# Row-scan phase: product order per output half, a double-buffered scaled row, and the residual subtraction split between GpSimd and VectorE

A Trainium2 kernel in raw Bass, reviewed for correctness before it was run.

## The reference

~~~python
import numpy as np
import jax
import jax.numpy as jnp
def _softmax(x, axis=-1):
    return jax.nn.softmax(x, axis=axis)
def _gelu(x):
    return jax.nn.gelu(x, approximate=True)
def _silu(x):
    return jax.nn.silu(x)
def _sigmoid(x):
    return jax.nn.sigmoid(x)
def _layernorm(x, axis=-1, eps=1e-05):
    m = jnp.mean(x, axis=axis, keepdims=True)
    v = jnp.var(x, axis=axis, keepdims=True)
    return (x - m) / jnp.sqrt(v + eps)
def _scatter_add(tgt, idx, src, axis=0):
    return tgt.at[idx].add(src)
def _segment_sum(src, seg, n):
    return jax.ops.segment_sum(src, seg, n)
kernel_name = 'mk_metaformer_d2_conv_nchw2048_r4_70dbf0'
def setup_inputs(seed: int=0):
    np.random.seed(seed)
    _w = jnp.asarray
    def _rec_inputs():
        import jax
        import jax.numpy as jnp
        _gk = jax.random.key(seed)
        x = -0.000125 + 0.9999 * jax.random.normal(jax.random.fold_in(_gk, 1), (4, 512, 16, 16), jnp.float32)
        return x
    x = _rec_inputs()
    def _L0_conv_setup():
        import jax, jax.numpy as jnp
        import numpy as np
        C = 512
        RED = 8
        D = C // RED
        key = jax.random.key(seed)
        ks = jax.random.split(key, 8)
        n, h, w = (4, 16, 16)
        x = jax.random.normal(ks[0], (n, C, h, w), dtype=jnp.float32)
        w1 = jax.random.normal(ks[1], (D, C), dtype=jnp.float32) * 0.02
        b1 = jnp.zeros((D,), dtype=jnp.float32)
        w2 = jax.random.normal(ks[2], (D, C), dtype=jnp.float32) * 0.02
        b2 = jnp.zeros((D,), dtype=jnp.float32)
        w3 = jax.random.normal(ks[3], (C, C), dtype=jnp.float32) * 0.02
        b3 = jnp.zeros((C,), dtype=jnp.float32)
        alpha = jnp.zeros((1,), dtype=jnp.float32)
        return {'x': x, 'w1': w1, 'b1': b1, 'w2': w2, 'b2': b2, 'w3': w3, 'b3': b3, 'alpha': alpha}
    _L0_conv_all = _L0_conv_setup()
    _L0_conv_in = {k: v for k, v in _L0_conv_all.items() if k in ('w1', 'b1', 'w2', 'b2', 'w3', 'b3', 'alpha')}
    del _L0_conv_all
    def _L0_ffn_setup():
        import jax, jax.numpy as jnp
        import numpy as np
        TOP_K = 4
        EPS = 1e-06
        def _rmsnorm(x, w):
            var = jnp.mean(x * x, axis=-1, keepdims=True)
            return x * jax.lax.rsqrt(var + EPS) * w
        key = jax.random.key(seed)
        ks = jax.random.split(key, 8)
        B, S, H, E, I, IS = (32, 1, 512, 16, 1024, 1024)
        s = 0.02
        return {'hidden_states': jax.random.normal(ks[0], (B, S, H), jnp.float32), 'ln_weight': jnp.ones((H,), jnp.float32), 'router_weight': jax.random.normal(ks[1], (H, E), jnp.float32) * s, 'gate_up_proj': jax.random.normal(ks[2], (E, H, 2 * I), jnp.float32) * s, 'down_proj': jax.random.normal(ks[3], (E, I, H), jnp.float32) * s, 'shared_gate_w': jax.random.normal(ks[4], (H, IS), jnp.float32) * s, 'shared_up_w': jax.random.normal(ks[5], (H, IS), jnp.float32) * s, 'shared_down_w': jax.random.normal(ks[6], (IS, H), jnp.float32) * s}
    _L0_ffn_all = _L0_ffn_setup()
    _L0_ffn_in = {k: v for k, v in _L0_ffn_all.items() if k in ('ln_weight', 'router_weight', 'gate_up_proj', 'down_proj', 'shared_gate_w', 'shared_up_w', 'shared_down_w')}
    del _L0_ffn_all
    def _L1_conv_setup():
        import jax, jax.numpy as jnp
        import numpy as np
        N, C, H, WD = (4, 512, 48, 24)
        KH = 9
        key = jax.random.key(seed)
        k1, k2, k3 = jax.random.split(key, 3)
        fea = jax.random.normal(k1, (N, C, H, WD), dtype=jnp.float32)
        W = jax.random.normal(k2, (C, C, KH, 1), dtype=jnp.float32) * 0.01
        b = jax.random.normal(k3, (C,), dtype=jnp.float32) * 0.01
        return {'fea': fea, 'W': W, 'b': b}
    _L1_conv_all = _L1_conv_setup()
    _L1_conv_in = {k: v for k, v in _L1_conv_all.items() if k in ('W', 'b')}
    del _L1_conv_all
    def _L1_ffn_setup():
        import jax, jax.numpy as jnp
        import numpy as np
        EPS = 1e-05
        def _rmsnorm(x, eps=1e-06):
            return x * jax.lax.rsqrt(jnp.mean(x * x, axis=-1, keepdims=True) + eps)
        def _act_quant(x):
            scale = 127.0 / jnp.clip(jnp.max(jnp.abs(x), axis=-1, keepdims=True), EPS)
            return jnp.clip(jnp.round(x * scale), -32, 127) / scale
        def _weight_quant(w):
            scale = 1.0 / jnp.clip(jnp.mean(jnp.abs(w)), EPS)
            return jnp.clip(jnp.round(w * scale), -1, 1) / scale
        def _ste(a, q):
            return a + jax.lax.stop_gradient(q - a)
        def _bitlinear(x, w):
            xn = _rmsnorm(x)
            xq = _ste(xn, _act_quant(xn))
            wq = _ste(w, _weight_quant(w))
            return jnp.einsum('bsd,hd->bsh', xq, wq)
        key = jax.random.key(seed)
        k_x, k1, k2, k3 = jax.random.split(key, 4)
        B, S, D, H = (4, 1024, 512, 1408)
        return {'x': jax.random.normal(k_x, (B, S, D), dtype=jnp.float32), 'w1': jax.random.normal(k1, (H, D), dtype=jnp.float32) * 0.02, 'w2': jax.random.normal(k2, (H, D), dtype=jnp.float32) * 0.02, 'w3': jax.random.normal(k3, (D, H), dtype=jnp.float32) * 0.02}
    _L1_ffn_all = _L1_ffn_setup()
    _L1_ffn_in = {k: v for k, v in _L1_ffn_all.items() if k in ('w1', 'w2', 'w3')}
    del _L1_ffn_all
    return {'x': x, 'L0_conv_w1': _L0_conv_in['w1'], 'L0_conv_b1': _L0_conv_in['b1'], 'L0_conv_w2': _L0_conv_in['w2'], 'L0_conv_b2': _L0_conv_in['b2'], 'L0_conv_w3': _L0_conv_in['w3'], 'L0_conv_b3': _L0_conv_in['b3'], 'L0_conv_alpha': _L0_conv_in['alpha'], 'L0_ffn_ln_weight': _L0_ffn_in['ln_weight'], 'L0_ffn_router_weight': _L0_ffn_in['router_weight'], 'L0_ffn_gate_up_proj': _L0_ffn_in['gate_up_proj'], 'L0_ffn_down_proj': _L0_ffn_in['down_proj'], 'L0_ffn_shared_gate_w': _L0_ffn_in['shared_gate_w'], 'L0_ffn_shared_up_w': _L0_ffn_in['shared_up_w'], 'L0_ffn_shared_down_w': _L0_ffn_in['shared_down_w'], 'L1_conv_W': _L1_conv_in['W'], 'L1_conv_b': _L1_conv_in['b'], 'L1_ffn_w1': _L1_ffn_in['w1'], 'L1_ffn_w2': _L1_ffn_in['w2'], 'L1_ffn_w3': _L1_ffn_in['w3']}
def reference(x, L0_conv_w1, L0_conv_b1, L0_conv_w2, L0_conv_b2, L0_conv_w3, L0_conv_b3, L0_conv_alpha, L0_ffn_ln_weight, L0_ffn_router_weight, L0_ffn_gate_up_proj, L0_ffn_down_proj, L0_ffn_shared_gate_w, L0_ffn_shared_up_w, L0_ffn_shared_down_w, L1_conv_W, L1_conv_b, L1_ffn_w1, L1_ffn_w2, L1_ffn_w3):
    import jax
    import jax.numpy as jnp
    def _L0_conv_ref(x, w1, b1, w2, b2, w3, b3, alpha):
        import jax, jax.numpy as jnp
        import numpy as np
        C = 512
        RED = 8
        D = C // RED
        n, c, h, w = x.shape
        hw = h * w
        xf = x.reshape(n, c, hw)
        e1 = jax.nn.relu(jnp.einsum('dc,ncp->ndp', w1, xf) + b1[None, :, None])
        e2 = jax.nn.relu(jnp.einsum('dc,ncp->ndp', w2, xf) + b2[None, :, None])
        assembly = jax.nn.relu(jnp.einsum('oc,ncp->nop', w3, xf) + b3[None, :, None])
        scores = jnp.einsum('ndi,ndj->nij', e1, e2)
        attn = jax.nn.softmax(scores, axis=-1)
        out = jnp.einsum('ncj,nij->nci', xf, attn)
        y = alpha[0] * out + assembly
        return y.reshape(n, c, h, w)
    def _L0_ffn_ref(hidden_states, ln_weight, router_weight, gate_up_proj, down_proj, shared_gate_w, shared_up_w, shared_down_w):
        import jax, jax.numpy as jnp
        import numpy as np
        TOP_K = 4
        EPS = 1e-06
        def _rmsnorm(x, w):
            var = jnp.mean(x * x, axis=-1, keepdims=True)
            return x * jax.lax.rsqrt(var + EPS) * w
        B, S, H = hidden_states.shape
        E = router_weight.shape[1]
        x = _rmsnorm(hidden_states, ln_weight).reshape(-1, H)
        T = x.shape[0]
        logits = x @ router_weight
        probs = jax.nn.softmax(logits, axis=-1)
        top_vals, top_idx = jax.lax.top_k(probs, TOP_K)
        aff = jnp.zeros((T, E), x.dtype).at[jnp.arange(T)[:, None], top_idx].set(top_vals)
        gu = jnp.einsum('th,ehi->eti', x, gate_up_proj)
        gate, up = jnp.split(gu, 2, axis=-1)
        h = jax.nn.silu(gate) * up
        expert_out = jnp.einsum('eti,eih->eth', h, down_proj)
        routed = jnp.einsum('te,eth->th', aff, expert_out)
        sh = jax.nn.silu(x @ shared_gate_w) * (x @ shared_up_w)
        shared = sh @ shared_down_w
        return (routed + shared).reshape(B, S, H)
    def _L1_conv_ref(fea, W, b):
        import jax, jax.numpy as jnp
        import numpy as np
        N, C, H, WD = (4, 512, 48, 24)
        KH = 9
        kh = W.shape[2]
        Wm = W[:, :, (kh - 1) // 2, 0]
        bb = b[None, :, None]
        def step(carry, x):
            new = jax.nn.relu(jnp.einsum('oc,ncw->now', Wm, carry) + bb) + x
            return (new, new)
        xs = jnp.moveaxis(fea, 2, 0)
        _, ys = jax.lax.scan(step, xs[0], xs[1:])
        down = jnp.concatenate([xs[:1], ys], axis=0)
        _, ys2 = jax.lax.scan(step, down[-1], down[:-1], reverse=True)
        stack = jnp.concatenate([ys2, down[-1:]], axis=0)
        return jnp.moveaxis(stack, 0, 2)
    def _L1_ffn_ref(x, w1, w2, w3):
        import jax, jax.numpy as jnp
        import numpy as np
        EPS = 1e-05
        def _rmsnorm(x, eps=1e-06):
            return x * jax.lax.rsqrt(jnp.mean(x * x, axis=-1, keepdims=True) + eps)
        def _act_quant(x):
            scale = 127.0 / jnp.clip(jnp.max(jnp.abs(x), axis=-1, keepdims=True), EPS)
            return jnp.clip(jnp.round(x * scale), -32, 127) / scale
        def _weight_quant(w):
            scale = 1.0 / jnp.clip(jnp.mean(jnp.abs(w)), EPS)
            return jnp.clip(jnp.round(w * scale), -1, 1) / scale
        def _ste(a, q):
            return a + jax.lax.stop_gradient(q - a)
        def _bitlinear(x, w):
            xn = _rmsnorm(x)
            xq = _ste(xn, _act_quant(xn))
            wq = _ste(w, _weight_quant(w))
            return jnp.einsum('bsd,hd->bsh', xq, wq)
        gate = jax.nn.silu(_bitlinear(x, w1))
        up = _bitlinear(x, w2)
        return _bitlinear(gate * up, w3)
    def _gn(v, G=32, eps=1e-05):
        B_, C_, H_, W_ = v.shape
        g = v.reshape(B_, G, C_ // G, H_, W_)
        m = jnp.mean(g, axis=(2, 3, 4), keepdims=True)
        s = jnp.var(g, axis=(2, 3, 4), keepdims=True)
        return ((g - m) / jnp.sqrt(s + eps)).reshape(v.shape)
    def _ln_c(v, eps=1e-06):
        m = jnp.mean(v, axis=1, keepdims=True)
        s = jnp.var(v, axis=1, keepdims=True)
        return (v - m) / jnp.sqrt(s + eps)
    def _ln_t(v, eps=1e-05):
        m = jnp.mean(v, axis=-1, keepdims=True)
        s = jnp.var(v, axis=-1, keepdims=True)
        return (v - m) / jnp.sqrt(s + eps)
    def _to_tokens(v):
        B_, C_, H_, W_ = v.shape
        return v.reshape(B_, C_, H_ * W_).transpose(0, 2, 1)
    def _from_tokens(t, like):
        B_, C_, H_, W_ = like.shape
        return t.transpose(0, 2, 1).reshape(B_, C_, H_, W_)
    x = x + _L0_conv_ref(_ln_c(x), L0_conv_w1, L0_conv_b1, L0_conv_w2, L0_conv_b2, L0_conv_w3, L0_conv_b3, L0_conv_alpha)
    t = _to_tokens(x)
    t = t + _L0_ffn_ref(_ln_t(t), L0_ffn_ln_weight, L0_ffn_router_weight, L0_ffn_gate_up_proj, L0_ffn_down_proj, L0_ffn_shared_gate_w, L0_ffn_shared_up_w, L0_ffn_shared_down_w)
    x = _from_tokens(t, x)
    x = x + _L1_conv_ref(_ln_c(x), L1_conv_W, L1_conv_b)
    t = _to_tokens(x)
    t = t + _L1_ffn_ref(_ln_t(t), L1_ffn_w1, L1_ffn_w2, L1_ffn_w3)
    x = _from_tokens(t, x)
    return x
_drawn_inputs = setup_inputs
def setup_inputs(seed=0):
    import zlib
    import numpy as np
    out = dict(_drawn_inputs(seed))
    spreads = {'L0_conv_b1': (0.0, 0.1),
     'L0_conv_b2': (0.0, 0.1),
     'L0_conv_b3': (0.0, 0.1),
     'L0_ffn_ln_weight': (1.0, 0.6)}
    factors = {'L0_ffn_router_weight': 3.97,
     'L0_ffn_gate_up_proj': 3.501,
     'L0_ffn_down_proj': 3.503,
     'L1_conv_b': 29.413}
    for name, (base, spread) in spreads.items():
        noise = np.random.default_rng([zlib.crc32(name.encode()), seed]).standard_normal(out[name].shape)
        drawn = base * np.exp(spread * noise) if base else spread * noise
        out[name] = jnp.asarray(drawn.astype(out[name].dtype))
    for name, factor in factors.items():
        out[name] = (out[name] * factor).astype(out[name].dtype)
    return out
~~~

## The kernel before

This version passed the check below.

Parts that the change does not touch are left out, as marked.

~~~python
from contextlib import ExitStack
import numpy as np
import concourse.bass as bass
from concourse import mybir
from concourse.alu_op_type import AluOpType as ALU
FP32 = mybir.dt.float32
F32R = mybir.dt.float32r
BF16 = mybir.dt.bfloat16
U32 = mybir.dt.uint32
F16 = mybir.dt.float16
F8 = mybir.dt.float8e4
ACT = mybir.ActivationFunctionType
AX = mybir.AxisListType
P = 128
BATCH, C, IMH, IMW = 4, 512, 16, 16
SP = IMH * IMW
TOK = BATCH * SP
NT = TOK // P
KC = C // P
D = 64
EXPERTS, TOPK = 16, 4
FF = 1024
CAP = 320
MAX_ROUNDS = -(-TOK // CAP)
ROUND_SLOTS = EXPERTS * CAP
SLOTS = -(-(MAX_ROUNDS * EXPERTS + 1) * CAP // P) * P
NARROW = 2 * P
W1, W3 = 1408, 1408 // P
ROUND = 12582912.0
QEPS = 1e-5
LN_C_EPS, LN_T_EPS, RMS_EPS = 1e-6, 1e-5, 1e-6
BOTH_SCALE, BOTH_EPS = 1.0 + RMS_EPS, LN_T_EPS * RMS_EPS
GROUP = 4
ABS_PARTS = 4
ABS_TILES = 4
FH = FF // P
PIECE = 2048
PIECES = 6
RING = 3
HALF = TOK // 2
DOWN_K = 4
LOW_SCALE = 256.0
BACK_RING = 8
# ... lines 44 to 51 left out
RSQRT_SEED = 1597463007.0
# ... lines 53 to 62 left out
def attention_and_routing(nc, io, keep):
    ctx = ExitStack()
    with ctx:
        def sb(name, shape, dt=FP32):
            return ctx.enter_context(nc.sbuf_tensor(name, shape, dt))
        def bank(name):
            return ctx.enter_context(nc.psum_tensor(name, [P, 512], FP32))
        def sem(name):
            return ctx.enter_context(nc.semaphore(name))
# ... lines 72 to 181 left out
        FIRST, REST = range(GROUP), range(GROUP, NT)
# ... lines 183 to 205 left out
        def _(pool):
# ... lines 207 to 214 left out
            pool.iota(expert_ids[:, :], pattern=[[1, EXPERTS]], base=0, channel_multiplier=0,
                      allow_small_or_imprecise_dtypes=True).then_inc(const_ready, 1)
            pool.iota(base[:, :], pattern=[[CAP, EXPERTS]], base=0, channel_multiplier=0,
                      allow_small_or_imprecise_dtypes=True).then_inc(const_ready, 1)
            pool.iota(token_ids[:, :], pattern=[[P, NT]], base=0, channel_multiplier=1).then_inc(const_ready, 1)
            pool.dma_start(io["slot_token"].rearrange("(p a) o -> p (a o)", p=P), zero_list[:, :]).then_inc(zeroed, 16)
            pool.wait_ge(abs_added, 1)
            nc.gpsimd.partition_all_reduce(abs_all[:, :], abs_sum[:, :], P, bass.bass_isa.ReduceOp.add).then_inc(abs_summed, 1)
            pool.wait_ge(scale_ready, 1)
            for i in range(2):
# ... lines 225 to 309 left out
        def _(pe):
# ... lines 311 to 337 left out
            def score(s):
# ... lines 339 to 342 left out
                nc.tensor.matmul(ps[:, 0:SP], e12[:, n % 2, 0, i * P:(i + 1) * P], e12[:, n % 2, 1, :],
                                 start=True, stop=True).then_inc(scored, 1)
            def assemble(s):
                if s >= 2:
# ... lines 347 to 421 left out
            nc.tensor.matmul(ps[:, P:2 * P], ones[:, :], mask[:, :, :].rearrange("p t e -> p (t e)"),
                             start=True, stop=True).then_inc(counted, 1)
        @block.vector
        def _(dve):
# ... lines 426 to 429 left out
            def settle():
                dve.wait_ge(dve_step, steps[0])
            def link(ins):
                step(ins)
                settle()
            V = nc.vector
            def normalise(tiles):
# ... lines 437 to 445 left out
                for t in tiles:
                    V.tensor_scalar(xn_tm[:, t, :], x_tm[:, t, :], mv[:, t, 0:1], rstd[:, t:t + 1],
                                    ALU.subtract, ALU.mult).then_inc(xn_ready, 1)
            def row_max(s):
                dve.wait_ge(scored, s + 1)
                V.tensor_reduce(nmax[:, s:s + 1], ps[:, 0:SP], AX.X, ALU.max,
                                negate=True).then_inc(max_ready, 1)
            def add_assembly(s):
                dve.wait_ge(w3_summed, s + 1)
# ... lines 455 to 492 left out
            for s in range(NT):
# ... lines 494 to 506 left out
                if s == GROUP + 1:
                    dve.wait_ge(scale_ready, 1)
                    link(V.tensor_scalar(weights[:, 2, :], weights[:, 2, :], w_scale[:, 2:3], ROUND, ALU.mult, ALU.add))
                if s == GROUP + 2:
                    cut_weights(2)
# ... lines 512 to 523 left out
            best = top[:, :, 0:1]
            V.tensor_tensor(elog[:, :, :], logits[:, :, :], best.to_broadcast([P, NT, EXPERTS]), ALU.subtract).then_inc(shifted_ready, 1)
            V.tensor_tensor(etop[:, :, :], top[:, :, 0:TOPK], best.to_broadcast([P, NT, TOPK]), ALU.subtract).then_inc(shifted_ready, 1)
            settle()
            link(V.tensor_copy(top_at_f[:, :, :], top_at[:, :, 0:TOPK]))
# ... lines 529 to 576 left out
def experts(nc, io, keep):
    ctx = ExitStack()
    with ctx:
        def sb(name, shape, dt=FP32):
            return ctx.enter_context(nc.sbuf_tensor(name, shape, dt))
        def bank(name):
            return ctx.enter_context(nc.psum_tensor(name, [P, 512], FP32))
        def sem(name):
            return ctx.enter_context(nc.semaphore(name))
# ... lines 586 to 601 left out
        conv, bias = got[:, 0:KC, :], got[0:1, KC, :]
        conv_hi, conv_lo = keep["conv_hi"], keep["conv_lo"]
        bias_hi, bias_lo = keep["bias_hi"], keep["bias_lo"]
        mv, rstd = keep["scan_mv"], keep["scan_rstd"]
# ... lines 606 to 631 left out
        got_in = [sem(f"got_in{j}") for j in range(BACK_RING)]
        added = sem("added")
        conv_in = sem("conv_in")
        conv_hi_ready = sem("conv_hi_ready")
        dve_step = sem("dve_step2")
        block = ctx.enter_context(nc.Block())
        ROUTED = tiles_of(CAP)
        SHARED = tiles_of(HALF)
        FIRST_HALVES = [(j, part) for j in range(2) for part in range(2)]
# ... lines 641 to 645 left out
        def _(sp):
# ... lines 647 to 651 left out
            def pieces(U, gate, up, down, first, last):
                for j in range(first, last):
                    if j < 4:
                        load(U, j, gate_up_piece(raw[j % RING], j, gate, up))
                    else:
                        v = down_view(raw[j % RING])
                        k = (j - 4) * DOWN_K
# ... lines 659 to 666 left out
            with sp.Fori(0, n) as r:
                with sp.Fori(0, EXPERTS) as e:
                    gu = io["gate_up"][bass.ds(e, 1), :, :].rearrange("o (k p) f -> p (o k) f", p=P)
                    dn = io["down"][bass.ds(e, 1), :, :].rearrange("o (k p) c -> p (o k) c", p=P)
                    pieces(r * EXPERTS + e + 1, gu[:, :, 0:FF], gu[:, :, FF:2 * FF], dn, 0, PIECES)
            last = n * EXPERTS + 1
# ... lines 673 to 675 left out
            pieces(last, *shared, RING, PIECES)
        @block.gpsimd
        def _(pool):
            def gather(u):
                pool.wait_ge(rows_turned, (u + 1) * KC)
                base = u * CAP
                ids = io["slot_token"]
                pool.dma_start(slot_ids[:, 0:2], ids[bass.ds(base, 2 * P), :]
                               .rearrange("(p j) o -> p (j o)", p=P)).then_inc(ids_in, 16)
                pool.dma_start(slot_ids[0:CAP - 2 * P, 2:3], ids[bass.ds(base + 2 * P, CAP - 2 * P), :]).then_inc(ids_in, 16)
                pool.wait_ge(ids_in, u * 32 + 32)
                pool.nop(nofuse=True)
                for j, w in enumerate(ROUTED):
                    pool.indirect_dma_start(
                        out=rows[0:w, j, :], out_offset=None, in_=io["tokens"],
                        in_offset=bass.IndirectOffsetOnAxis(ap=slot_ids[0:w, j:j + 1], axis=0)).then_inc(rows_in, 16)
            def store(u):
                pool.wait_ge(y_taken, u + 2)
                base = u * CAP
                pool.dma_start(io["slot_y"][bass.ds(base, 2 * P), :].rearrange("(p j) c -> p j c", p=P),
                               y_sb[:, 0:2, :]).then_inc(y_out, 16)
                pool.dma_start(io["slot_y"][bass.ds(base + 2 * P, CAP - 2 * P), :],
                               y_sb[0:CAP - 2 * P, 2, :]).then_inc(y_out, 16)
                pool.wait_ge(y_out, u * 32 + 32)
                pool.sem_inc(y_free, 1)
            def bring_back(source):
                for i in range(NT * TOPK):
                    k, t = divmod(i, NT)
                    if i >= BACK_RING:
                        pool.wait_ge(added, i - BACK_RING + 1)
                    pool.indirect_dma_start(
                        out=got[:, i % BACK_RING, :], out_offset=None, in_=source,
                        in_offset=bass.IndirectOffsetOnAxis(ap=slots[:, t, k:k + 1], axis=0)).then_inc(got_in[i % BACK_RING], 16)
            for t in range(NT):
                for k in range(TOPK):
                    pool.indirect_dma_start(
                        out=io["slot_token"], out_offset=bass.IndirectOffsetOnAxis(ap=slots[:, t, k:k + 1], axis=0),
                        in_=token_ids[:, t:t + 1], in_offset=None).then_inc(listed, 16)
            pool.sem_inc(y_free, 1)
# ... lines 715 to 720 left out
            pool.wait_ge(rows_in, n * (EXPERTS * 48) + 48)
            pool.nop(nofuse=True)
            with pool.If(n < 2):
                bring_back(io["slot_y"][0:ROUND_SLOTS, :])
# ... lines 725 to 727 left out
        def _(act):
            S = nc.scalar
            def hi(U, j, part):
# ... lines 731 to 735 left out
                elif j == 2:
                    act.wait_ge(y_summed, U)
                else:
                    act.wait_ge(gu_summed, U * FH + 2 * (j - 2))
                c = slice(part * PIECE // 2, (part + 1) * PIECE // 2)
                S.copy(w_hi[:, j % RING, c], raw[j % RING][:, c]).then_inc(hi_ready, 1)
            def hidden(U, m, n):
# ... lines 743 to 766 left out
            act.wait_ge(conv_in, 32)
            S.copy(conv_hi[:, :, :], conv).then_inc(conv_hi_ready, 1)
            S.copy(bias_hi[:, :], bias).then_inc(conv_hi_ready, 1)
            turn(1, CAP)
# ... lines 771 to 783 left out
        def _(dve):
            V = nc.vector
# ... lines 786 to 793 left out
            def lo(U, j, part):
                dve.wait_ge(hi_ready, U * (2 * PIECES) + (2 * j + part + 1))
                c = slice(part * PIECE // 2, (part + 1) * PIECE // 2)
                V.tensor_tensor(w_lo[:, j % RING, c], raw[j % RING][:, c], w_hi[:, j % RING, c].bitcast(FP32),
                                ALU.subtract).then_inc(split_ready, 1)
            def hidden(U, m, n):
                dve.wait_ge(silu_ready, U * FH + m + 1)
# ... lines 801 to 803 left out
                V.tensor_tensor(h_lo[:, m, 0:n], hid[:, m % 2, 0:n], h_hi[:, m, 0:n].bitcast(FP32),
                                ALU.subtract).then_inc(h_ready, 1)
            def turn(i, n):
                for k in range(KC):
                    dve.wait_ge(x_hi_ready, i * KC + k + 1)
                    V.tensor_tensor(x_lo[:, k, 0:n], turn_ps[k][:, 0:n], x_hi[:, k, 0:n].bitcast(FP32),
                                    ALU.subtract).then_inc(x_lo_ready, 1)
            def add_shared():
                dve.wait_ge(y_summed, 1)
# ... lines 813 to 821 left out
            def add_back(i):
                k, t = divmod(i, NT)
                dve.wait_ge(got_in[i % BACK_RING], 16 * (i // BACK_RING + 1))
                if k:
                    dve.wait_ge(added, i - NT + 1)
                V.scalar_tensor_tensor(x_tm[:, t, :], got[:, i % BACK_RING, :], aff[:, t, k:k + 1], x_tm[:, t, :],
                                       ALU.mult, ALU.add).then_inc(added, 1)
            def beside_last(m):
                for i in range(3 * (m - 1), 3 * m):
# ... lines 831 to 834 left out
            for j, part in FIRST_HALVES:
                if (j, part) == (1, 0):
                    turn(0, HALF)
                lo(0, j, part)
            unit(0, HALF, lambda m: None)
            dve.wait_ge(conv_hi_ready, 2)
            link(V.tensor_tensor(conv, conv, conv_hi[:, :, :], ALU.subtract))
            link(V.tensor_tensor(bias, bias, bias_hi[:, :], ALU.subtract))
            V.tensor_scalar(conv_lo[:, :, :], conv, LOW_SCALE, None, ALU.mult)
            V.tensor_scalar(bias_lo[:, :], bias, LOW_SCALE, None, ALU.mult)
            turn(1, CAP)
            for j, part in FIRST_HALVES:
# ... lines 847 to 849 left out
            with dve.Fori(0, n * EXPERTS) as u:
                unit(u + 1, CAP, lambda m: None)
                turn(u + 2, CAP)
                for j, part in FIRST_HALVES:
# ... lines 854 to 857 left out
            for i in range(3 * (FH - 1), NT * TOPK):
                add_back(i)
            dve.wait_ge(added, NT * TOPK)
            for t in range(len(SHARED)):
                step(V.bn_stats(st[:, t, :], x_tm[:, t, :]))
# ... lines 863 to 873 left out
        def _(pe):
            T = nc.tensor
# ... lines 876 to 880 left out
            def three(out, hi_a, lo_a, hi_b, lo_b, first, last):
                T.matmul(out, hi_a, hi_b, start=first, stop=False)
                T.matmul(out, hi_a, lo_b, start=False, stop=False)
                return T.matmul(out, lo_a, hi_b, start=False, stop=last)
            def unit(U, tiles, next_rows):
                n = sum(tiles)
                for j in range(4):
                    pe.wait_ge(split_ready, U * (2 * PIECES) + 2 * (j + 1 + RING))
                    hi_w, lo_w = gu_view(w_hi[:, j % RING, :]), gu_view(w_lo[:, j % RING, :])
                    for i in range(2):
                        m = 2 * j + i
                        pe.wait_ge(hid_ready, U * FH + m + 1)
                        for g, ps in enumerate((gate_ps[i], up_ps[i])):
                            for k in range(KC):
                                c = slice(i * P, (i + 1) * P)
                                mm = three(ps[:, 0:n], hi_w[:, k, g, c], lo_w[:, k, g, c], x_hi[:, k, 0:n], x_lo[:, k, 0:n],
                                           k == 0, k == KC - 1)
                        mm.then_inc(gu_summed, 1)
                for d in range(2):
                    j = 4 + d
                    pe.wait_ge(split_ready, U * (2 * PIECES) + 2 * (j + 1 + RING))
                    if d == 0 and not (isinstance(U, int) and U == 0):
                        pe.wait_ge(y_taken, U)
                    hi_w, lo_w = down_view(w_hi[:, j % RING, :]), down_view(w_lo[:, j % RING, :])
                    steps = [(k, i) for k in range(DOWN_K) for i in range(len(tiles))]
                    if d == 1 and not next_rows:
                        steps = [(k, i) for i in range(len(tiles)) for k in range(DOWN_K)]
                        pe.wait_ge(h_ready, U * FH + FH)
                    for k, i in steps:
                        m, w = d * DOWN_K + k, tiles[i]
                        c = slice(i * P, i * P + w)
                        if i == 0 and (d == 0 or next_rows):
                            pe.wait_ge(h_ready, U * FH + m + 1)
                        mm = three(y_ps[i][0:w, :], h_hi[:, m, c], h_lo[:, m, c], hi_w[:, k, :], lo_w[:, k, :],
                                   m == 0, m == FH - 1)
                        if k == DOWN_K - 1 and d == 1 and not next_rows:
                            mm.then_inc(y_summed, 1)
                    if d == 0:
                        mm.then_inc(half_summed, 1)
                        pe.wait_ge(h_ready, U * FH + FH)
                        if next_rows:
                            pe.wait_ge(*next_rows)
                            turn(ROUTED)
                    elif next_rows:
                        mm.then_inc(y_summed, 1)
            turn(SHARED)
            pe.wait_ge(x_lo_ready, KC)
            unit(0, SHARED, (rows_in, 16 * len(ROUTED)))
            n = rounds_of(pe)
            with pe.Fori(0, n * EXPERTS) as u:
                pe.wait_ge(x_lo_ready, (u + 2) * KC)
                few = pe.value_load(narrow[0:1, bass.ds(u, 1)], min_val=0, max_val=1)
                next_rows = (rows_in, (u + 2) * (16 * len(ROUTED)))
                with pe.If(few > 0):
                    unit(u + 1, tiles_of(NARROW), next_rows)
                with pe.Else():
                    unit(u + 1, ROUTED, next_rows)
            last = n * EXPERTS + 1
            pe.wait_ge(x_lo_ready, (last + 1) * KC)
            pe.wait_ge(shared_in, 16)
            turn(SHARED)
            pe.wait_ge(x_lo_ready, (last + 2) * KC)
            unit(last, SHARED, None)
SIDE = BATCH * IMW
def scan(nc, io, keep):
    ctx = ExitStack()
    with ctx:
        def sb(name, shape, dt=FP32):
            return ctx.enter_context(nc.sbuf_tensor(name, shape, dt))
        def bank(name):
            return ctx.enter_context(nc.psum_tensor(name, [P, 512], FP32))
        def sem(name):
            return ctx.enter_context(nc.semaphore(name))
        x_tm, ident, state = keep["x_tm"], keep["ident"], keep["state"]
        conv_hi, conv_lo = keep["conv_hi"], keep["conv_lo"]
        bias_hi, bias_lo = keep["bias_hi"], keep["bias_lo"]
        mv, rstd = keep["scan_mv"], keep["scan_rstd"]
        ones_row = sb("ones_row", [1, SIDE], F16)
        low_row = sb("low_row", [1, SIDE], F16)
        row_hi = sb("row_hi", [P, KC, SIDE], F16)
        row_hi_low = sb("row_hi_low", [P, KC, SIDE], F16)
        row_lo = sb("row_lo", [P, KC, SIDE], F16)
        xc = sb("xc", [P, NT, C])
        step_ps = [[bank(f"step_ps{a}{b}") for b in range(2)] for a in range(2)]
        turn_ps = [bank(f"turn2_ps{a}") for a in range(4)]
        ones_ready = sem("ones_ready")
        xc_ready = sem("xc_ready")
        xc_turned = sem("xc_turned")
        state_ready = sem("state_ready")
        stepped = sem("stepped")
        hi_made = sem("hi_made")
        hi_low_made = sem("hi_low_made")
        lo_made = sem("lo_made")
        added = sem("row_added")
        block = ctx.enter_context(nc.Block())
        def steps(eng, one):
            with eng.Fori(0, (IMH - 2) // 2) as i:
                one(2 * i, 2 * i + 1, 0)
                one(2 * i + 1, 2 * i + 2, 1)
            one(IMH - 2, IMH - 1, 0)
            one(IMH - 1, IMH - 2, 1)
            with eng.Fori(0, (IMH - 2) // 2) as i:
                one(2 * i + IMH, IMH - 3 - 2 * i, 0)
                one(2 * i + IMH + 1, IMH - 4 - 2 * i, 1)
        @block.gpsimd
        def _(pool):
            pool.memset(ones_row[:, :], 1.0).then_inc(ones_ready, 1)
            pool.memset(low_row[:, :], 1.0 / LOW_SCALE).then_inc(ones_ready, 1)
        @block.scalar
        def _(act):
            S = nc.scalar
            for t in range(NT):
                n, h = t // 2, (t % 2) * IMH // 2
                act.wait_ge(xc_turned, t + 1)
                S.copy(state[:, h:h + IMH // 2, :, n, :].rearrange("p h k w -> p k h w"),
                       turn_ps[t % 4][:, :].rearrange("p (k h w) -> p k h w", k=KC, w=IMW)).then_inc(state_ready, 1)
            def low(s):
                for g in range(2):
                    k = slice(2 * g, 2 * g + 2)
                    act.wait_ge(hi_made, 2 * s + g + 3)
                    act.nop(nofuse=True)
                    S.mul(row_hi_low[:, k, :], row_hi[:, k, :], 1.0 / LOW_SCALE).then_inc(hi_low_made, 1)
            low(-1)
            steps(act, lambda s, new, parity: low(s))
        @block.tensor
        def _(pe):
            T = nc.tensor
            for t in range(NT):
                pe.wait_ge(xc_ready, t + 1)
                if t >= 4:
                    pe.wait_ge(state_ready, t - 3)
                for k in range(KC):
                    mm = T.transpose(turn_ps[t % 4][:, k * P:(k + 1) * P], xc[:, t, k * P:(k + 1) * P], ident[:, :])
                mm.then_inc(xc_turned, 1)
            pe.wait_ge(ones_ready, 2)
            def one(s, new, parity):
                def out(m):
                    return step_ps[parity][m // 2][:, (m % 2) * SIDE:(m % 2 + 1) * SIDE]
                def products(weights, row, k, m, **flags):
                    return T.matmul(out(m), weights[:, k, m * P:(m + 1) * P], row[:, k, :], skip_group_check=True,
                                    start=False, **flags)
                pe.wait_ge(added, 2 * s + 1)
                for m in range(KC):
                    T.matmul(out(m), bias_hi[:, m * P:(m + 1) * P], ones_row[:, :], start=(m % 2 == 0), stop=False,
                             skip_group_check=True)
                    T.matmul(out(m), bias_lo[:, m * P:(m + 1) * P], low_row[:, :], start=False, stop=False,
                             skip_group_check=True)
                for g in range(2):
                    pe.wait_ge(hi_made, 2 * s + g + 1)
                    for k in (2 * g, 2 * g + 1):
                        for m in range(KC):
                            products(conv_hi, row_hi, k, m, stop=False)
                for g in range(2):
                    pe.wait_ge(hi_low_made, 2 * s + g + 1)
                    for k in (2 * g, 2 * g + 1):
                        for m in range(KC):
                            products(conv_lo, row_hi_low, k, m, stop=False)
                pe.wait_ge(lo_made, 2 * s + 1)
                for k in (0, 1):
                    for m in range(KC):
                        products(conv_hi, row_lo, k, m, stop=False)
                pe.wait_ge(lo_made, 2 * s + 2)
                for g in range(2):
                    for m in (2 * g, 2 * g + 1):
                        for k in (2, 3):
                            mm = products(conv_hi, row_lo, k, m, stop=(k == 3))
                    mm.then_inc(stepped, 1)
            steps(pe, one)
        @block.vector
        def _(dve):
            V = nc.vector
            dve.sem_inc(added, 3)
            def centre(t):
                V.tensor_scalar(xc[:, t, :], x_tm[:, t, :], mv[:, t, 0:1], rstd[:, t:t + 1],
                                ALU.subtract, ALU.mult).then_inc(xc_ready, 1)
            for t in range(NT):
                centre(t)
            dve.wait_ge(state_ready, NT)
            def chunks(new, g):
                k = slice(2 * g, 2 * g + 2)
                row = state[:, new, k, :, :].rearrange("p k n w -> p k (n w)") if isinstance(new, int) else \
                    state[:, bass.ds(new, 1), k, :, :].rearrange("p o k n w -> p (o k) (n w)")
                return k, row
            for g in range(2):
                k, row = chunks(0, g)
                V.tensor_copy(row_hi[:, k, :], row).then_inc(hi_made, 1)
                dve.wait_ge(hi_made, g + 1)
                V.tensor_tensor(row_lo[:, k, :], row, row_hi[:, k, :], ALU.subtract).then_inc(lo_made, 1)
            def one(s, new, parity):
                def add(g, out):
                    k, row = chunks(new, g)
                    return V.scalar_tensor_tensor(out if out is not None else row,
                                                  step_ps[parity][g][:, 0:2 * SIDE].rearrange("p (k c) -> p k c", k=2),
                                                  0.0, row, ALU.max, ALU.add)
                for g in range(2):
                    k, row = chunks(new, g)
                    dve.wait_ge(stepped, 2 * s + g + 1)
                    dve.wait_ge(hi_low_made, 2 * s + g + 1)
                    dve.nop(nofuse=True)
                    add(g, row_hi[:, k, :]).then_inc(hi_made, 1)
                for g in range(2):
                    k, row = chunks(new, g)
                    dve.wait_ge(hi_made, 2 * s + 4)
                    dve.nop(nofuse=True)
                    add(g, None).then_inc(added, 1)
                for g in range(2):
                    k, row = chunks(new, g)
                    dve.wait_ge(added, 2 * s + g + 4)
                    dve.nop(nofuse=True)
                    V.tensor_tensor(row_lo[:, k, :], row, row_hi[:, k, :], ALU.subtract).then_inc(lo_made, 1)
            steps(dve, one)
def ternary_ffn(nc, io, keep):
    ctx = ExitStack()
    with ctx:
        def sb(name, shape, dt=FP32):
            return ctx.enter_context(nc.sbuf_tensor(name, shape, dt))
        def bank(name):
            return ctx.enter_context(nc.psum_tensor(name, [P, 512], FP32))
        def sem(name):
            return ctx.enter_context(nc.semaphore(name))
        x_tm, ident, state = keep["x_tm"], keep["ident"], keep["state"]
        ternary, inv_ws = keep["ternary"], keep["inv_ws"]
        ident_b = sb("ident_b", [P, P], BF16)
        st = sb("st3", [P, NT, 6])
        mv = sb("mv3", [P, NT, 2])
        stat = sb("stat", [P, 16, NT])
        scratch = sb("scratch3", [P, 2 * NT])
        z = sb("z3", [P, NT, C])
        q = sb("q", [P, NT, C], BF16)
        q_cm = sb("q_cm", [P, NT, KC, P], BF16)
        silu = sb("silu", [P, 2, 512])
        h = sb("h", [P, 4, W1])
        hsq = sb("hsq", [P, W1])
        hq = sb("hq", [P, 4, W1], BF16)
        h_cm = sb("h_cm", [P, 2, W3, P], BF16)
        stack = sb("stack", [P, NT, KC, P])
        out_cm = sb("out_cm", [P, KC, TOK])
        gu_ps = [bank("g0"), bank("u0"), bank("g1"), bank("u1")]
        ht_ps = [bank("ht0"), bank("ht1")]
        x_ps = bank("x_ps")
        y_ps = bank("y3_ps")
        ident_ready = sem("ident_ready")
        stack_ready = sem("stack_ready")
        stack_turned = sem("stack_turned")
        x3_ready = sem("x3_ready")
        rstd_ready = sem("rstd_ready")
        z_ready = [sem("z_even_ready"), sem("z_odd_ready")]
        q_scale_ready = sem("q_scale_ready")
        zr_ready = [sem("zr_act_ready"), sem("zr_pool_ready")]
        q_ready = sem("q_ready")
        q_turned = sem("q_turned")
        q_cm_ready = sem("q_cm_ready")
        gu_summed = sem("gu3_summed")
        silu_ready = sem("silu3_ready")
        h_ready = sem("h3_ready")
# ... lines 1136 to 1148 left out
        PARTS = [(0, 512), (512, 512), (1024, 384)]
# ... lines 1150 to 1152 left out
        RSTD, SHIFT, ZMAX, Q, INV_Q, G_SCALE, U_SCALE, HSS, HRMS, HMAX, HA, HQ, Y_SCALE = range(13)
        HALF_TILES = NT // 2
        ACT_ZR, POOL_ZR = [0, 2], [1, 3, 4, 5, 6, 7]
        QUANT_AFTER = {0: (4, 5), 1: (6, 7)}
        TURN_AFTER = {0: (2, 3), 1: (4, 5), 2: (6, 7)}
        def col(i, t):
            return stat[:, i, t:t + 1]
        def cols(i, t0, t1):
            return stat[:, i, t0:t1]
        def half(ps, n=512):
            return ps[:, :].bitcast(BF16)[:, 0:n]
        def scale_and_round(eng, engine, t, done):
# ... lines 1165 to 1167 left out
        def _(sp):
# ... lines 1169 to 1172 left out
            sp.wait_ge(out_sent, 16 * BATCH)
        @block.gpsimd
        def _(pool):
            pool.wait_ge(rstd_ready, 1)
            for t in range(1, NT, 2):
                nc.gpsimd.tensor_scalar(z[:, t, :], x_tm[:, t, :], col(RSTD, t), col(SHIFT, t),
                                        ALU.mult, ALU.add).then_inc(z_ready[1], 1)
            for t in POOL_ZR:
                scale_and_round(pool, nc.gpsimd, t, zr_ready[1])
        @block.scalar
        def _(act):
            S = nc.scalar
            for t in range(NT):
                n, row = t // 2, (t % 2) * IMH // 2
                S.copy(stack[:, t, :, :].rearrange("p k (h w) -> p k h w", w=IMW),
                       state[:, row:row + IMH // 2, :, n, :].rearrange("p h k w -> p k h w")).then_inc(stack_ready, 1)
            S.copy(ident_b[:, :], ident[:, :]).then_inc(ident_ready, 1)
            act.wait_ge(rstd_ready, 1)
# ... lines 1191 to 1196 left out
            def q_copy(t):
                act.wait_ge(q_turned, t + 1)
                S.copy(q_cm[:, t, :, :], half(ht_ps[t % 2]).rearrange("p (k m) -> p k m", k=KC)).then_inc(q_cm_ready, 1)
            def square(t):
                act.wait_ge(h_ready, 3 * t + 3)
# ... lines 1202 to 1207 left out
            def h_copy(t):
                act.wait_ge(h_turned, t + 1)
                if t >= 2:
                    act.wait_ge(y_summed, t - 1)
                S.copy(h_cm[:, t % 2, 0:8, :], half(ht_ps[0], 1024).rearrange("p (k m) -> p k m", k=8)).then_inc(h_cm_ready, 1)
                S.copy(h_cm[:, t % 2, 8:W3, :], half(ht_ps[1], 384).rearrange("p (k m) -> p k m", k=3)).then_inc(h_cm_ready, 1)
            def out_copy(t):
                act.wait_ge(x4_turned, t + 1)
# ... lines 1216 to 1251 left out
        def _(pe):
            T = nc.tensor
# ... lines 1254 to 1262 left out
            def turn_q(t):
# ... lines 1264 to 1266 left out
                for k in range(KC):
                    mm = T.transpose(half(ht_ps[t % 2])[:, k * P:(k + 1) * P], q[:, t, k * P:(k + 1) * P], ident_b[:, :])
                mm.then_inc(q_turned, 1)
            def turn_h(t):
                pe.wait_ge(hq_ready, t + 1)
                if t == 0:
                    pe.wait_ge(q_cm_ready, NT)
                else:
                    pe.wait_ge(h_cm_ready, 2 * t)
                for k in range(W3):
                    dst = half(ht_ps[0], 1024)[:, k * P:(k + 1) * P] if k < 8 else half(ht_ps[1])[:, (k - 8) * P:(k - 7) * P]
                    mm = T.transpose(dst, hq[:, t % 4, k * P:(k + 1) * P], ident_b[:, :])
                mm.then_inc(h_turned, 1)
            def second(t):
                pe.wait_ge(h_cm_ready, 2 * t + 2)
                if t:
                    pe.wait_ge(x4_ready, t)
                else:
                    pe.wait_ge(x3_ready, NT)
                for k in range(W3):
# ... lines 1287 to 1329 left out
        def _(dve):
            V = nc.vector
# ... lines 1332 to 1336 left out
            def step(ins):
                done[0] += 1
                ins.then_inc(dve_step, 1)
            def quant_scale(t0, t1, rms, top, a, to, inv):
                a, to, inv, rms = cols(a, t0, t1), cols(to, t0, t1), cols(inv, t0, t1), cols(rms, t0, t1)
                link(V.tensor_tensor(a, cols(top, t0, t1), rms, ALU.mult))
                link(V.tensor_scalar(a, a, QEPS, None, ALU.max))
                step(V.tensor_scalar(inv, a, 1.0 / 127.0, None, ALU.mult))
                link(V.reciprocal(to, a))
                return V.scalar_tensor_tensor(to, to, 127.0, rms, ALU.mult, ALU.mult)
            def stats(t):
                dve.wait_ge(x3_ready, t + 1)
                step(V.bn_stats(st[:, t, :], x_tm[:, t, :]))
            def z_max(t):
                dve.wait_ge(z_ready[t % 2], t // 2 + 1)
                step(V.tensor_reduce(col(ZMAX, t), z[:, t, :], AX.X, ALU.max, apply_absolute_value=True))
            def q_scales(part):
                t0, t1 = part * HALF_TILES, (part + 1) * HALF_TILES
# ... lines 1355 to 1361 left out
            def quant(t):
                mine, ready = (ACT_ZR, zr_ready[0]) if t in ACT_ZR else (POOL_ZR, zr_ready[1])
                dve.wait_ge(ready, mine.index(t) + 1)
                V.tensor_scalar(q[:, t, :], z[:, t, :], -ROUND, -32.0, ALU.add, ALU.max).then_inc(q_ready, 1)
            def h_max(t):
                dve.wait_ge(h_ready, 3 * t + 3)
                step(V.tensor_reduce(col(HMAX, t), h[:, t % 4, :], AX.X, ALU.max, apply_absolute_value=True))
            def h_quant(t):
                dve.wait_ge(hr_ready, t + 1)
# ... lines 1371 to 1426 left out
def program(nc, io):
    with ExitStack() as ctx:
        def sb(name, shape, dt=FP32):
            return ctx.enter_context(nc.sbuf_tensor(name, shape, dt))
# ... lines 1431 to 1443 left out
        attention_and_routing(nc, io, keep)
        keep["conv_hi"] = sb("conv_hi", [P, KC, C], F16)
        keep["conv_lo"] = sb("conv_lo", [P, KC, C], F16)
        keep["bias_hi"] = sb("bias_hi", [1, C], F16)
        keep["bias_lo"] = sb("bias_lo", [1, C], F16)
        keep["scan_mv"] = sb("scan_mv", [P, NT, 2])
        keep["scan_rstd"] = sb("scan_rstd", [P, NT])
        experts(nc, io, keep)
        keep["state"] = sb("state", [P, IMH, KC, BATCH, IMW])
        scan(nc, io, keep)
        ternary_ffn(nc, io, keep)
def kernel(**inputs):
    import concourse.bacc as bacc
    from concourse.bass_utils import run_bass_kernel_spmd
    nc = bacc.Bacc("TRN2", target_bir_lowering=False, num_devices=1)
    a = {k: np.asarray(v) for k, v in inputs.items()}
    host = {
# ... lines 1461 to 1470 left out
    io = {k: nc.dram_tensor(f"in_{k}", v.shape, FP32, kind="ExternalInput").ap() for k, v in host.items()}
    io["tokens"] = nc.dram_tensor("tokens", (TOK, C), FP32, kind="Internal").ap()
    io["slot_token"] = nc.dram_tensor("slot_token", (SLOTS, 1), U32, kind="Internal").ap()
    io["slot_y"] = nc.dram_tensor("slot_y", (SLOTS, C), FP32, kind="Internal").ap()
    io["out"] = nc.dram_tensor("out", a["x"].shape, FP32, kind="ExternalOutput").ap()
# ... lines 1476 to 1479 left out
~~~

## The change

The change shortens the serial chain of each step of the row scan. TensorE now finishes output chunks 0 and 1 completely before it starts the low-order products of chunks 2 and 3, so VectorE can form the first half of the new row while TensorE works on the second half. The scaled copy `row_hi_low` gets two buffers so that ScalarE can prepare the next row while the current one is still being read. The residual `row_lo` of the first half moves to GpSimd, and `lo_made` becomes one semaphore per half.

~~~diff
--- before.py
+++ after.py
@@ -957,9 +957,9 @@
         mv, rstd = keep["scan_mv"], keep["scan_rstd"]
         ones_row = sb("ones_row", [1, SIDE], F16)
         low_row = sb("low_row", [1, SIDE], F16)
         row_hi = sb("row_hi", [P, KC, SIDE], F16)
-        row_hi_low = sb("row_hi_low", [P, KC, SIDE], F16)
+        row_hi_low = sb("row_hi_low", [P, 2, KC, SIDE], F16)
         row_lo = sb("row_lo", [P, KC, SIDE], F16)
         xc = sb("xc", [P, NT, C])
         step_ps = [[bank(f"step_ps{a}{b}") for b in range(2)] for a in range(2)]
         turn_ps = [bank(f"turn2_ps{a}") for a in range(4)]
@@ -969,9 +969,9 @@
         state_ready = sem("state_ready")
         stepped = sem("stepped")
         hi_made = sem("hi_made")
         hi_low_made = sem("hi_low_made")
-        lo_made = sem("lo_made")
+        lo_made = [sem(f"lo_made{g}") for g in range(2)]
         added = sem("row_added")
         block = ctx.enter_context(nc.Block())
         def steps(eng, one):
             with eng.Fori(0, (IMH - 2) // 2) as i:
@@ -981,28 +981,40 @@
             one(IMH - 1, IMH - 2, 1)
             with eng.Fori(0, (IMH - 2) // 2) as i:
                 one(2 * i + IMH, IMH - 3 - 2 * i, 0)
                 one(2 * i + IMH + 1, IMH - 4 - 2 * i, 1)
+        def chunks(new, g):
+            k = slice(2 * g, 2 * g + 2)
+            row = state[:, new, k, :, :].rearrange("p k n w -> p k (n w)") if isinstance(new, int) else \
+                state[:, bass.ds(new, 1), k, :, :].rearrange("p o k n w -> p (o k) (n w)")
+            return k, row
         @block.gpsimd
         def _(pool):
             pool.memset(ones_row[:, :], 1.0).then_inc(ones_ready, 1)
             pool.memset(low_row[:, :], 1.0 / LOW_SCALE).then_inc(ones_ready, 1)
+            def one(s, new, parity):
+                k, row = chunks(new, 0)
+                pool.wait_ge(added, 2 * s + 4)
+                pool.wait_ge(stepped, 2 * s + 2)
+                pool.nop(nofuse=True)
+                nc.gpsimd.tensor_tensor(row_lo[:, k, :], row, row_hi[:, k, :], ALU.subtract).then_inc(lo_made[0], 1)
+            steps(pool, one)
         @block.scalar
         def _(act):
             S = nc.scalar
             for t in range(NT):
                 n, h = t // 2, (t % 2) * IMH // 2
                 act.wait_ge(xc_turned, t + 1)
                 S.copy(state[:, h:h + IMH // 2, :, n, :].rearrange("p h k w -> p k h w"),
                        turn_ps[t % 4][:, :].rearrange("p (k h w) -> p k h w", k=KC, w=IMW)).then_inc(state_ready, 1)
-            def low(s):
+            def low(s, to):
                 for g in range(2):
                     k = slice(2 * g, 2 * g + 2)
                     act.wait_ge(hi_made, 2 * s + g + 3)
                     act.nop(nofuse=True)
-                    S.mul(row_hi_low[:, k, :], row_hi[:, k, :], 1.0 / LOW_SCALE).then_inc(hi_low_made, 1)
-            low(-1)
-            steps(act, lambda s, new, parity: low(s))
+                    S.mul(row_hi_low[:, to, k, :], row_hi[:, k, :], 1.0 / LOW_SCALE).then_inc(hi_low_made, 1)
+            low(-1, 0)
+            steps(act, lambda s, new, parity: low(s, 1 - parity))
         @block.tensor
         def _(pe):
             T = nc.tensor
             for t in range(NT):
@@ -1015,11 +1027,11 @@
             pe.wait_ge(ones_ready, 2)
             def one(s, new, parity):
                 def out(m):
                     return step_ps[parity][m // 2][:, (m % 2) * SIDE:(m % 2 + 1) * SIDE]
-                def products(weights, row, k, m, **flags):
+                def products(weights, row, k, m, stop=False):
                     return T.matmul(out(m), weights[:, k, m * P:(m + 1) * P], row[:, k, :], skip_group_check=True,
-                                    start=False, **flags)
+                                    start=False, stop=stop)
                 pe.wait_ge(added, 2 * s + 1)
                 for m in range(KC):
                     T.matmul(out(m), bias_hi[:, m * P:(m + 1) * P], ones_row[:, :], start=(m % 2 == 0), stop=False,
                              skip_group_check=True)
@@ -1028,23 +1040,23 @@
                 for g in range(2):
                     pe.wait_ge(hi_made, 2 * s + g + 1)
                     for k in (2 * g, 2 * g + 1):
                         for m in range(KC):
-                            products(conv_hi, row_hi, k, m, stop=False)
-                for g in range(2):
-                    pe.wait_ge(hi_low_made, 2 * s + g + 1)
-                    for k in (2 * g, 2 * g + 1):
-                        for m in range(KC):
-                            products(conv_lo, row_hi_low, k, m, stop=False)
-                pe.wait_ge(lo_made, 2 * s + 1)
-                for k in (0, 1):
-                    for m in range(KC):
-                        products(conv_hi, row_lo, k, m, stop=False)
-                pe.wait_ge(lo_made, 2 * s + 2)
-                for g in range(2):
-                    for m in (2 * g, 2 * g + 1):
-                        for k in (2, 3):
-                            mm = products(conv_hi, row_lo, k, m, stop=(k == 3))
+                            products(conv_hi, row_hi, k, m)
+                for half in range(2):
+                    outs = (2 * half, 2 * half + 1)
+                    for g in range(2):
+                        if half == 0:
+                            pe.wait_ge(hi_low_made, 2 * s + g + 1)
+                        for k in (2 * g, 2 * g + 1):
+                            for m in outs:
+                                products(conv_lo, row_hi_low[:, parity, :, :], k, m)
+                    for g in range(2):
+                        if half == 0:
+                            pe.wait_ge(lo_made[g], s + 1)
+                        for k in (2 * g, 2 * g + 1):
+                            for m in outs:
+                                mm = products(conv_hi, row_lo, k, m, stop=(k == KC - 1))
                     mm.then_inc(stepped, 1)
             steps(pe, one)
         @block.vector
         def _(dve):
@@ -1055,40 +1067,37 @@
                                 ALU.subtract, ALU.mult).then_inc(xc_ready, 1)
             for t in range(NT):
                 centre(t)
             dve.wait_ge(state_ready, NT)
-            def chunks(new, g):
-                k = slice(2 * g, 2 * g + 2)
-                row = state[:, new, k, :, :].rearrange("p k n w -> p k (n w)") if isinstance(new, int) else \
-                    state[:, bass.ds(new, 1), k, :, :].rearrange("p o k n w -> p (o k) (n w)")
-                return k, row
             for g in range(2):
                 k, row = chunks(0, g)
                 V.tensor_copy(row_hi[:, k, :], row).then_inc(hi_made, 1)
                 dve.wait_ge(hi_made, g + 1)
-                V.tensor_tensor(row_lo[:, k, :], row, row_hi[:, k, :], ALU.subtract).then_inc(lo_made, 1)
+                V.tensor_tensor(row_lo[:, k, :], row, row_hi[:, k, :], ALU.subtract).then_inc(lo_made[g], 1)
             def one(s, new, parity):
                 def add(g, out):
                     k, row = chunks(new, g)
                     return V.scalar_tensor_tensor(out if out is not None else row,
                                                   step_ps[parity][g][:, 0:2 * SIDE].rearrange("p (k c) -> p k c", k=2),
                                                   0.0, row, ALU.max, ALU.add)
-                for g in range(2):
+                def make_hi(g):
                     k, row = chunks(new, g)
                     dve.wait_ge(stepped, 2 * s + g + 1)
                     dve.wait_ge(hi_low_made, 2 * s + g + 1)
                     dve.nop(nofuse=True)
                     add(g, row_hi[:, k, :]).then_inc(hi_made, 1)
-                for g in range(2):
-                    k, row = chunks(new, g)
-                    dve.wait_ge(hi_made, 2 * s + 4)
+                def keep_row(g):
+                    dve.wait_ge(hi_made, 2 * s + g + 3)
                     dve.nop(nofuse=True)
                     add(g, None).then_inc(added, 1)
-                for g in range(2):
-                    k, row = chunks(new, g)
-                    dve.wait_ge(added, 2 * s + g + 4)
-                    dve.nop(nofuse=True)
-                    V.tensor_tensor(row_lo[:, k, :], row, row_hi[:, k, :], ALU.subtract).then_inc(lo_made, 1)
+                make_hi(0)
+                keep_row(0)
+                make_hi(1)
+                keep_row(1)
+                k, row = chunks(new, 1)
+                dve.wait_ge(added, 2 * s + 5)
+                dve.nop(nofuse=True)
+                V.tensor_tensor(row_lo[:, k, :], row, row_hi[:, k, :], ALU.subtract).then_inc(lo_made[1], 1)
             steps(dve, one)
 def ternary_ffn(nc, io, keep):
     ctx = ExitStack()
     with ctx:
~~~

## The check

The check is the build for the chip, then a run in the instruction-level simulator with its race detector on. The run must end, and the outputs must be finite and agree with the reference within bounds. The ways it can end:

A. it passes
B. a data race: two accesses to the same memory (SBUF, PSUM or DRAM) that nothing orders, a PSUM bank conflict among them
C. a semaphore race: a wait that different increments can meet, or an increment or clear that is not ordered with a wait and can change what the wait sees
D. deadlock or hang: instructions wait on each other for ever, whether the build finds the cycle, the simulator stops, or the run times out
E. NaN or inf turns up in an output or on the way
F. wrong values: finite, but they differ from the reference by more than the check allows
G. a read of memory that was never written or still holds another tile's data, or an access out of bounds
H. the build refuses the kernel: no space, an operand or instruction that the hardware rules do not allow, or a check of the builder such as low-precision accumulation
I. the chip stops the program with an error

## The review, before the run

There are 30 steps: s = 0..13, 14, 15, 16..29. `parity` equals s % 2 throughout, across the join between the loops.

**`row_lo`, the riskiest buffer.** TensorE now reads all four chunks in both halves of step s, so the first `stepped` increment no longer frees any of it.
- GpSimd rewrites chunks 0–1 only after `pool.wait_ge(stepped, 2 * s + 2)`, which is the end of step s.
- VectorE rewrites chunks 2–3 after `make_hi(1)`, which waited for `stepped` at 2s+2.
- Both reuses are therefore safe, and the two writers touch disjoint bytes.

**GpSimd's inputs.** `added` starts at 3. `keep_row(0)` of step s brings it to 2s+4 and `keep_row(1)` to 2s+5.
- `pool.wait_ge(added, 2 * s + 4)` means exactly that the first half of the state row is written. `keep_row(0)` itself waited for `hi_made` at 2s+3, so `row_hi` is covered too.
- VectorE next overwrites `row_hi` chunks 0–1 after `stepped` reaches 2s+3. TensorE gets there only after `lo_made[0]` reaches s+2, which is this GpSimd instruction.
- `state[14]` is written at s = 13 and again at s = 15; the same chain through step 14 orders GpSimd's read between them.

**`lo_made`.** VectorE gives each semaphore 1 at the start, and each step adds 1. TensorE waits for s+1, so step 0 needs 1 and step 29 needs 30.
- `lo_made[0]` has two incrementing engines. GpSimd's first increment needs `stepped` at 2, and TensorE reaches 2 only after seeing VectorE's increment. The two are ordered, and no wait can be met by the wrong one.
- Chunks 2–3 have their own semaphore, so the unordered GpSimd and VectorE increments within a step do not mix.

**`row_hi_low`.** `low(-1, 0)` fills buffer 0 for step 0, and `low(s, 1 - parity)` fills buffer (s+1) % 2 for step s+1.
- The last reader of that buffer was step s−1. `low(s)` waits for `hi_made` at 2s+3, which needs `stepped` at 2s+1, so step s−1 has ended.
- While ScalarE writes, the second half of step s reads the other buffer. The two buffers are needed, and they suffice.
- `hi_low_made` is 2 after the prologue and gains 2 per step. TensorE's waits for 2s+1 and 2s+2 match.

**`row_hi`.** All its products come before the first `stepped` increment. ScalarE's read of the previous row is covered by `dve.wait_ge(hi_low_made, 2 * s + g + 1)`.

**PSUM.** `out(m)` puts m = 0, 1 in one bank and m = 2, 3 in the other, so the halves coincide with banks. `make_hi(0)` and `keep_row(0)` read the first bank while TensorE writes the second. The Trainium skill's page on PSUM makes bank and quadrant the unit of collision, and these banks differ. Reuse two steps later waits for `added` at 2s+1, after both `keep_row` calls of step s−2. The start flags are unchanged, and every output gets its stop at k = 3.

**Deadlock.** Every wait in step s is met by step s−1 or by an earlier event in step s. No wait asks for a later one.

**Shapes and hardware rules.** `row_hi_low[:, to, k, :]` is [P, 2, 64], like `row_hi[:, k, :]`. The buffer grows by 512 bytes per partition, far below what the next phase allocates. All GpSimd operands are in SBUF, as the skill's GPSIMD page requires. `chunks` now sits at function scope and takes each engine's own loop register.

**Numerics.** The products are the same set in another order, accumulated in fp32. The subtraction has the same fp32 and fp16 operands as before.

**Tail.** The last GpSimd write is awaited by nobody inside the block. The earlier version left ScalarE's last `S.mul` and VectorE's last subtract equally unawaited and passed, so the end of the block has to order them.

**Least trusted.** The new GpSimd `tensor_tensor` deserves least trust: it has mixed dtypes and a register-held row offset, and no visible GpSimd compute instruction used such an offset before. The two-engine increment of `lo_made[0]` comes second.

Chances: A 88%, B 4%, C 2%, D 1%, E 0.5%, F 1.5%, G 0.5%, H 2%, I 0.5%.

Forecast: A.

## The result

The version passed the check. It also gave the right result on a Trainium2 chip.

## Which parts matter

Each of these was run through the same check:

- the change without its part at lines 1019 to 1046 (from `def products(weights, row, k, m, **flags):`) of the kernel before: was refused by the build ("AssertionError: matmul output free dimension mismatch: expected 256 (rhs free dimension), but got 64 /   line 1060, in _: steps(pe, one) /   line 978, in steps: one(2 * i, 2 * i + 1, 0)")

## Why

Every wait in the 30 steps (s = 0 to 29) is met by the prologue or by an event that comes earlier. The places most open to a fault are the buffers and counters whose readers or writers moved.

**`row_lo`.** TensorE now reads all four chunks in each half of a step, so the first `stepped` increment frees none of them. GpSimd rewrites chunks 0–1 behind `pool.wait_ge(stepped, 2 * s + 2)`, the end of step s. VectorE rewrites chunks 2–3 after `make_hi(1)`, which waited for the same count. Waiting for 2s+1 on GpSimd would let it overwrite chunks that the second half still reads. That slip was not run.

**GpSimd's inputs.** `added` starts at 3, `keep_row(0)` brings it to 2s+4 and `keep_row(1)` to 2s+5. So `pool.wait_ge(added, 2 * s + 4)` is met exactly when the first half of the new row is in `state`. A wait one lower would already be met by step s−1, and GpSimd could read the old row. `keep_row(0)` also waits for `hi_made` at 2s+3, which covers `row_hi`. The next overwrite of `row_hi` chunks 0–1 needs `stepped` at 2s+3. TensorE gets there only after `pe.wait_ge(lo_made[g], s + 1)` has seen this GpSimd increment.

**`lo_made`.** One counter shared by both engines, with the old thresholds 2s+1 and 2s+2, would have let VectorE's increment meet the wait meant for chunks 0–1, since the two subtractions are unordered within a step (not run). The list gives each half its own counter. `lo_made[0]` still has two incrementing engines, but VectorE adds only the first 1. GpSimd's first addition needs `stepped` at 2, which TensorE reaches only after seeing that 1.

**`row_hi_low`.** `low(s, 1 - parity)` writes the buffer that step s+1 reads. It waits for `hi_made` at 2s+3, hence for `stepped` at 2s+1, so step s−1, the last reader of that buffer, has ended. ScalarE may run during the second half of step s, which still reads all four chunks of the other buffer. With one buffer and the same waits the two could overlap (not run).

**PSUM.** `out(m)` puts m = 0, 1 in one bank and m = 2, 3 in another. `make_hi(0)` and `keep_row(0)` read the first bank while TensorE writes the second. TensorE starts step s in banks last used by step s−2 after `pe.wait_ge(added, 2 * s + 1)`, which counts both `keep_row` calls of step s−2.

**`row_hi`.** All its products still precede the first `stepped` increment. ScalarE's read is covered by `dve.wait_ge(hi_low_made, 2 * s + g + 1)`.

**The run with a part left out.** Keeping the old TensorE code with the new buffer was refused: "matmul output free dimension mismatch: expected 256 (rhs free dimension), but got 64". The old call indexes `row[:, k, :]` on a tensor that is now [P, 2, KC, SIDE], which gives 4 × 64 = 256 columns. The new call passes `row_hi_low[:, parity, :, :]` and gets 64.

That run shows only that the buffer's shape and TensorE's indexing belong together. No run weakened a wait, merged the `lo_made` counters, or returned to one buffer. What each of these would do rests on the counting above. What the change does to speed is not shown.

## On a chip

A simulator pass leaves open whether GpSimd's mixed fp32 and fp16 subtraction at a register-held row behaves the same on silicon; the stated chip run, which gave the right result, answers that for these inputs. The Trainium skill's page "GPSIMD Engine Reference" warns that consecutive Pool instructions do not order its cores against each other. By the code that does not bite here, because each GpSimd subtraction reads and writes the same partitions, and its inputs are written by VectorE and awaited through a semaphore.

## The review in hindsight

The forecast of A was right. The deciding step was noticing that "the first `stepped` increment no longer frees any of it" and then matching GpSimd's wait to the end of the step, not to its first half. The same count, carried through `row_hi_low`, showed why two buffers are needed and why they suffice.

The review also closed the two-engine increment of `lo_made[0]` by a chain through TensorE. It still named that increment second among the places it trusted least.

The deadlock paragraph is thinner than the rest. "Every wait in step s is met by step s−1 or by an earlier event in step s" is stated as a result, and the reader must collect the waits from the other paragraphs. The statement does hold when they are listed, with the prologue counted as the step before step 0 and `pe.wait_ge(added, 2 * s + 1)` met already by step s−2.

The place named as least trusted, the mixed-dtype GpSimd `tensor_tensor` with a register offset, could not be settled by reading. The build, the simulator and the chip run accepted it.

## What to carry to other kernels

When a loop's products are reordered so that one half of the outputs finishes early, list again which inputs each half reads: an early completion signal frees only what no later half still needs. Inputs still read after the early signal need a wait that covers their last read, such as one for the end of the step, or a second buffer whose writer waits for the last read of that buffer. When a second engine takes over part of the producing, check which increments can meet each wait: separate semaphores keep the parts apart, and where one semaphore still has two incrementing engines and a wait asks for only some of their increments, show the chain that orders them. When a buffer gains a dimension, change every indexed use with it; here the old TensorE indexing was refused by the build.
